# A change to a kernel

A Trainium2 kernel in Tile for eight cores. Each change is traced through the code before it is run; then its result is given, and at the end why.

## The reference

~~~python
import numpy as np
import jax
import jax.numpy as jnp
def _softmax(x, axis=-1):
    return jax.nn.softmax(x, axis=axis)
def _gelu(x):
    return jax.nn.gelu(x, approximate=True)
def _silu(x):
    return jax.nn.silu(x)
def _sigmoid(x):
    return jax.nn.sigmoid(x)
def _layernorm(x, axis=-1, eps=1e-05):
    m = jnp.mean(x, axis=axis, keepdims=True)
    v = jnp.var(x, axis=axis, keepdims=True)
    return (x - m) / jnp.sqrt(v + eps)
def _scatter_add(tgt, idx, src, axis=0):
    return tgt.at[idx].add(src)
def _segment_sum(src, seg, n):
    return jax.ops.segment_sum(src, seg, n)
kernel_name = 'mk_seq_postln_d1_jaxref_r4_e854fa'
def setup_float32(seed: int=0):
    np.random.seed(seed)
    _w = jnp.asarray
    def _L0_attn_setup():
        import jax, jax.numpy as jnp
        import numpy as np
        B, S, D = (2, 512, 256)
        H = 16
        HD = D // H
        def _rope_tables(seq_len, head_dim, dtype):
            pos = jnp.arange(seq_len, dtype=dtype)
            inv = jnp.power(10000.0, -2.0 * jnp.arange(head_dim // 2, dtype=dtype) / head_dim)
            ang = pos[:, None] * inv[None, :]
            cos_pos = jnp.repeat(jnp.cos(ang), 2, axis=-1)
            sin_pos = jnp.repeat(jnp.sin(ang), 2, axis=-1)
            return (cos_pos, sin_pos)
        def _rotate_half_interleaved(x):
            x2 = jnp.stack([-x[..., 1::2], x[..., 0::2]], axis=-1)
            return x2.reshape(x.shape)
        key = jax.random.key(0)
        ks = jax.random.split(key, 4)
        scale = 1.0 / np.sqrt(D)
        return {'hidden_states': jax.random.normal(ks[0], (B, S, D), jnp.float32), 'Wq': jax.random.normal(ks[1], (D, D), jnp.float32) * scale, 'bq': jnp.zeros((D,), jnp.float32), 'Wk': jax.random.normal(ks[2], (D, D), jnp.float32) * scale, 'bk': jnp.zeros((D,), jnp.float32), 'Wv': jax.random.normal(ks[3], (D, D), jnp.float32) * scale, 'bv': jnp.zeros((D,), jnp.float32)}
    _L0_attn_in = _L0_attn_setup()
    def _L0_ffn_setup():
        import jax, jax.numpy as jnp
        import numpy as np
        DIM = 256
        def _reference_tuple_inner(x, W_r, W_k, W_v, mu_r, mu_k):
            B, T, C = x.shape
            x_prev = jnp.concatenate([jnp.zeros((B, 1, C), x.dtype), x[:, :-1, :]], axis=1)
            xr = mu_r * x + (1.0 - mu_r) * x_prev
            xk = mu_k * x + (1.0 - mu_k) * x_prev
            r = jax.nn.sigmoid(jnp.einsum('btc,dc->btd', xr, W_r))
            k = jnp.einsum('btc,dc->btd', xk, W_k)
            k_act = jnp.square(jax.nn.relu(k))
            out = r * jnp.einsum('btc,dc->btd', k_act, W_v)
            new_state = x[:, -1, :]
            return (out, new_state)
        key = jax.random.key(0)
        ks = jax.random.split(key, 6)
        B, T, C = (8, 512, DIM)
        x = jax.random.normal(ks[0], (B, T, C), dtype=jnp.float32)
        s = 1.0 / np.sqrt(C)
        W_r = jax.random.uniform(ks[1], (C, C), jnp.float32, -s, s)
        W_k = jax.random.uniform(ks[2], (C, C), jnp.float32, -s, s)
        W_v = jax.random.uniform(ks[3], (C, C), jnp.float32, -s, s)
        mu_r = jax.random.uniform(ks[4], (C,), jnp.float32)
        mu_k = jax.random.uniform(ks[5], (C,), jnp.float32)
        return {'x': x, 'W_r': W_r, 'W_k': W_k, 'W_v': W_v, 'mu_r': mu_r, 'mu_k': mu_k}
    _L0_ffn_in = _L0_ffn_setup()
    _d = {'L0_attn_hidden_states': _L0_attn_in['hidden_states'], 'L0_attn_Wq': _L0_attn_in['Wq'], 'L0_attn_bq': _L0_attn_in['bq'], 'L0_attn_Wk': _L0_attn_in['Wk'], 'L0_attn_bk': _L0_attn_in['bk'], 'L0_attn_Wv': _L0_attn_in['Wv'], 'L0_attn_bv': _L0_attn_in['bv'], 'L0_ffn_W_r': _L0_ffn_in['W_r'], 'L0_ffn_W_k': _L0_ffn_in['W_k'], 'L0_ffn_W_v': _L0_ffn_in['W_v'], 'L0_ffn_mu_r': _L0_ffn_in['mu_r'], 'L0_ffn_mu_k': _L0_ffn_in['mu_k']}
    _x0 = _d['L0_attn_hidden_states']
    _d['L0_attn_hidden_states'] = jax.random.normal(jax.random.fold_in(jax.random.key(0), 1), (2, 2048, 256), dtype=_x0.dtype)
    del _x0
    return _d
def reference_float32(L0_attn_hidden_states, L0_attn_Wq, L0_attn_bq, L0_attn_Wk, L0_attn_bk, L0_attn_Wv, L0_attn_bv, L0_ffn_W_r, L0_ffn_W_k, L0_ffn_W_v, L0_ffn_mu_r, L0_ffn_mu_k):
    def _L0_attn_ref(hidden_states, Wq, bq, Wk, bk, Wv, bv):
        import jax, jax.numpy as jnp
        import numpy as np
        B, S, D = (2, 512, 256)
        H = 16
        HD = D // H
        def _rope_tables(seq_len, head_dim, dtype):
            pos = jnp.arange(seq_len, dtype=dtype)
            inv = jnp.power(10000.0, -2.0 * jnp.arange(head_dim // 2, dtype=dtype) / head_dim)
            ang = pos[:, None] * inv[None, :]
            cos_pos = jnp.repeat(jnp.cos(ang), 2, axis=-1)
            sin_pos = jnp.repeat(jnp.sin(ang), 2, axis=-1)
            return (cos_pos, sin_pos)
        def _rotate_half_interleaved(x):
            x2 = jnp.stack([-x[..., 1::2], x[..., 0::2]], axis=-1)
            return x2.reshape(x.shape)
        b, s, d = hidden_states.shape
        q = hidden_states @ Wq + bq
        k = hidden_states @ Wk + bk
        v = hidden_states @ Wv + bv
        q = q.reshape(b, s, H, HD).transpose(0, 2, 1, 3)
        k = k.reshape(b, s, H, HD).transpose(0, 2, 1, 3)
        v = v.reshape(b, s, H, HD).transpose(0, 2, 1, 3)
        cos_pos, sin_pos = _rope_tables(s, HD, hidden_states.dtype)
        q = q * cos_pos + _rotate_half_interleaved(q) * sin_pos
        k = k * cos_pos + _rotate_half_interleaved(k) * sin_pos
        scores = jnp.einsum('bhqd,bhkd->bhqk', q, k) / jnp.sqrt(jnp.asarray(HD, hidden_states.dtype))
        probs = jax.nn.softmax(scores, axis=-1)
        ctx = jnp.einsum('bhqk,bhkd->bhqd', probs, v)
        ctx = ctx.transpose(0, 2, 1, 3).reshape(b, s, d)
        return ctx
    def _L0_ffn_ref(x, W_r, W_k, W_v, mu_r, mu_k):
        import jax, jax.numpy as jnp
        import numpy as np
        DIM = 256
        def _reference_tuple_inner(x, W_r, W_k, W_v, mu_r, mu_k):
            B, T, C = x.shape
            x_prev = jnp.concatenate([jnp.zeros((B, 1, C), x.dtype), x[:, :-1, :]], axis=1)
            xr = mu_r * x + (1.0 - mu_r) * x_prev
            xk = mu_k * x + (1.0 - mu_k) * x_prev
            r = jax.nn.sigmoid(jnp.einsum('btc,dc->btd', xr, W_r))
            k = jnp.einsum('btc,dc->btd', xk, W_k)
            k_act = jnp.square(jax.nn.relu(k))
            out = r * jnp.einsum('btc,dc->btd', k_act, W_v)
            new_state = x[:, -1, :]
            return (out, new_state)
        return _reference_tuple_inner(x, W_r, W_k, W_v, mu_r, mu_k)[0]
    x = L0_attn_hidden_states
    x = _layernorm(x + _L0_attn_ref(x, L0_attn_Wq, L0_attn_bq, L0_attn_Wk, L0_attn_bk, L0_attn_Wv, L0_attn_bv), axis=-1)
    x = _layernorm(x + _L0_ffn_ref(x, L0_ffn_W_r, L0_ffn_W_k, L0_ffn_W_v, L0_ffn_mu_r, L0_ffn_mu_k), axis=-1)
    return x
_drawn_inputs = setup_float32
def setup_float32(seed=0):
    import zlib
    import numpy as np
    out = dict(_drawn_inputs(seed))
    spreads = {'L0_attn_bq': (0.0, 0.8), 'L0_attn_bk': (0.0, 0.8), 'L0_attn_bv': (0.0, 0.1)}
    factors = {'L0_ffn_W_r': 3.17, 'L0_ffn_mu_r': 6.415}
    for name, (base, spread) in spreads.items():
        noise = np.random.default_rng([zlib.crc32(name.encode()), seed]).standard_normal(out[name].shape)
        drawn = base * np.exp(spread * noise) if base else spread * noise
        out[name] = jnp.asarray(drawn.astype(out[name].dtype))
    for name, factor in factors.items():
        out[name] = (out[name] * factor).astype(out[name].dtype)
    return out
def setup_inputs():
    return {k: jnp.asarray(v).astype(jnp.bfloat16) for k, v in setup_float32(0).items()}
def reference(**inputs):
    out = reference_float32(**{k: v.astype(jnp.float32) for k, v in inputs.items()})
    return jax.tree.map(lambda v: v.astype(jnp.bfloat16), out)
~~~

## The kernel

This version passes the check below. Parts that the changes do not touch are left out, as marked.

~~~python
import contextlib
import numpy as np
import ml_dtypes
import concourse.bass as bass
import concourse.tile as tile
from concourse import mybir
BF = mybir.dt.bfloat16
F32 = mybir.dt.float32
ACT = mybir.ActivationFunctionType
ALU = mybir.AluOpType
GROUPS = [list(range(8))]
S = 2048
D = 256
NA = 386
# ... lines 15 to 23 left out
def _tables():
# ... lines 25 to 31 left out
    ident = np.eye(128, dtype=np.float32)
# ... lines 33 to 38 left out
    return tab, tabe, mask, np.concatenate([ident, dup, perm], axis=1)
def kernel(tc, ins, outs):
# ... lines 41 to 43 left out
    bf = ml_dtypes.bfloat16
    tab_np, tabe_np, mask_np, const_np = _tables()
    tab_d = nc.inline_tensor(tab_np.astype(bf), name="ropetab")
    tabe_d = nc.inline_tensor(tabe_np.astype(bf), name="ropeext")
    mask_d = nc.inline_tensor(mask_np, name="maskx")
    const_d = nc.inline_tensor(const_np.astype(bf), name="constm")
    PE, AC, DV = mybir.EngineType.PE, mybir.EngineType.Activation, mybir.EngineType.DVE
    with contextlib.ExitStack() as st:
# ... lines 52 to 61 stand in the diff
        wq = cp.tile([128, 2, D], BF, name="wq")
        wkk = cp.tile([128, 2, D], BF, name="wkk")
        wv = cp.tile([128, 2, D], BF, name="wv")
        const = cp.tile([128, 384], BF, name="const")
        brow = [cp.tile([64, 4], BF, name=f"brow{i}") for i in range(2)]
        tabe = cp.tile([128, 2], BF, name="tabe")
        maskx = cp.tile([2, 1], F32, name="maskx")
        xe = cp.tile([2, D], BF, name="xe")
        bvb = cp.tile([128, D], BF, name="bvb")
        mu = cp.tile([128, 2, 2], BF, name="mu")
        wf = {n: cp.tile([128, 2, D], BF, name=n) for n in ("W_r", "W_k", "W_v")}
# ... lines 73 to 91 left out
        nc.sync.dma_start(out=xe[0:1, :], in_=x[0][bass.ds(offs[0] + 127, 1), :])
        nc.sync.dma_start(out=xe[1:2, :], in_=x[0][bass.ds(offs[3] + 511, 1), :])
# ... lines 94 to 99 left out
        ident = const[:, 0:128]
# ... lines 101 to 103 left out
        dummy = cp.tile([128, 512], BF, name="dummy")
        vaug = cp.tile([128, 16, 16, 32], BF, name="vaug")
# ... lines 106 to 108 left out
        xeT = cp.tile([128, 2, 2], BF, name="xeT")
# ... lines 110 to 112 left out
        xbv = cp.tile([128, 4, D], F32, name="xbv")
        xbve = cp.tile([2, D], F32, name="xbve")
        mv1 = cp.tile([128, 4, 2], F32, name="mv1")
        rs1 = cp.tile([128, 4], F32, name="rs1")
        mv2 = cp.tile([128, 3, 2], F32, name="mv2")
        rs2 = cp.tile([128, 3], F32, name="rs2")
        def stack(src, dst, eng):
            eng.tensor_copy(out=dst[..., 0:16], in_=src)
            nd = len(src.shape)
            pat = "p a (i two) -> p a i two" if nd == 3 else "p b a (i two) -> p b a i two"
            s2 = src.rearrange(pat, two=2)
            d2 = dst[..., 16:32].rearrange(pat, two=2)
            eng.tensor_copy(out=d2[..., 0], in_=s2[..., 1])
            eng.tensor_copy(out=d2[..., 1], in_=s2[..., 0])
        def stack_w(n, w, eng, g0, g1):
            for h in range(2) if g1 - g0 > 1 else (slice(0, 2),):
                s = w[:, h, 64 * g0 : 64 * g1]
                d = wst[n][:, h, g0:g1, :]
                if isinstance(h, slice):
                    stack(
                        s.rearrange("p h (a e) -> p h a e", e=16),
                        d.rearrange("p h g (a e) -> p h (g a) e", e=32),
                        eng,
                    )
                else:
                    stack(
                        s.rearrange("p (a e) -> p a e", e=16), d.rearrange("p g (a e) -> p (g a) e", e=32), eng
                    )
        nc.gpsimd.memset(vaug[:, 0:4, :, 16:32], 1.0)
        nc.gpsimd.memset(vaug[:, 4:16, :, 16:32], 1.0)
        nc.gpsimd.memset(mv1[:], 1.0)
        stack_w("q", wq, nc.gpsimd, 1, 4)
        stack_w("k", wkk, nc.gpsimd, 1, 4)
        nc.gpsimd.dma_start(out=bvb[:], in_=ins["L0_attn_bv"][None, :].to_broadcast([128, D]))
        for i, n in enumerate(("mu_r", "mu_k")):
            nc.gpsimd.dma_start(out=mu[:, i, :], in_=ins["L0_ffn_" + n].rearrange("(h p) -> p h", p=128))
        for n in ("W_r", "W_k", "W_v"):
            nc.gpsimd.dma_start(out=wf[n][:], in_=ins["L0_ffn_" + n].rearrange("(h p) d -> p h d", p=128))
        for t in (1, 2, 3, 0):
# ... lines 152 to 171 stand in the diff
                for t in range(4):
                    nc.tensor.transpose(
                        ps[:, h, 128 * t : 128 * t + 128], xs[s][:, t, h * 128 : (h + 1) * 128], ident
                    )
            nc.vector.tensor_copy(out=xT[s][:], in_=ps[:])
        def proj_k(g, s, lo, hi):
            ps = mi([128, hi - lo], F32, "kps")
            for h in range(2):
                nc.tensor.matmul(
                    ps[:], lhsT=wst["k"][:, h, g, :], rhs=xT[s][:, h, lo:hi], start=h == 0, stop=h == 1
                )
            nc.vector.scalar_tensor_tensor(
                out=KT[g][s][:, lo:hi],
                in0=ps[:],
                scalar=bcol[:, 4 + g : 5 + g],
                in1=tab[s][:, lo:hi],
                op0=ALU.add,
                op1=ALU.mult,
            )
        qtmp = {}
        def q_first(g, parts, key):
            n = sum(p[1] for p in parts)
            ps = mi([128, n], F32, "qps")
            t = wk.tile([128, n], BF, tag=f"qt{key}", name="qtmp")
            qtmp[g, key] = t
            lo = 0
            for rhs, m, tb in parts:
                for h in range(2):
                    nc.tensor.matmul(
                        ps[:, lo : lo + m], lhsT=wst["q"][:, h, g, :], rhs=rhs(h), start=h == 0, stop=h == 1
                    )
                lo += m
            lo = 0
            for rhs, m, tb in parts:
                nc.vector.scalar_tensor_tensor(
                    out=t[:, lo : lo + m],
                    in0=ps[:, lo : lo + m],
                    scalar=bcol[:, g : g + 1],
                    in1=tb,
                    op0=ALU.add,
                    op1=ALU.mult,
                )
                lo += m
        def q_second(g, key, dst, eng=None):
            t = qtmp[g, key]
            ps = mi([128, t.shape[1]], F32, "qps2")
            nc.tensor.matmul(ps[:], lhsT=dup, rhs=t[:], start=True, stop=True)
            if eng is nc.scalar:
                nc.scalar.copy(out=dst, in_=ps[:])
            else:
                nc.vector.tensor_copy(out=dst, in_=ps[:])
        def qa1(g):
            q_first(
                g,
                [(lambda h: xT[0][:, h, 128:512], 384, tab[0][:, 128:512]), (lambda h: xeT[:, h, :], 2, tabe[:])],
                "A",
            )
        def qa2(g, eng=None):
            q_second(g, "A", QTA[g][:], eng)
        def qb1(gs):
            ps = mi([128, len(gs), 128], F32, "qbps")
            t = wk.tile([128, len(gs), 128], BF, tag=f"qtB{len(gs)}", name="qtmpB", bufs=1)
            qtmp["B", gs] = t
            for i, g in enumerate(gs):
# ... lines 236 to 239 left out
            for i, g in enumerate(gs):
                nc.vector.scalar_tensor_tensor(
# ... lines 242 to 245 left out
                    op0=ALU.add,
                    op1=ALU.mult,
                )
        def qb2(gs, eng=None):
            ps = mi([128, len(gs) * 128], F32, "qbps2")
            nc.tensor.matmul(
                ps[:], lhsT=dup, rhs=qtmp["B", gs][:].rearrange("p g n -> p (g n)"), start=True, stop=True
            )
            o = QTB[:, gs[0] : gs[-1] + 1, :].rearrange("p g n -> p (g n)")
            if eng is nc.scalar:
# ... lines 256 to 258 left out
        vdone = set()
        def proj_v(t2):
            ps = mi([128, 2, 256], F32, "vps")
# ... lines 262 to 271 left out
            nc.vector.tensor_copy(
                out=vaug[:, 2 * t2 : 2 * t2 + 2, :, 0:16], in_=ps[:].rearrange("p i (a e) -> p i a e", e=16)
            )
            vdone.update((2 * t2, 2 * t2 + 1))
        wT = {}
        def ffn_weights(n, i):
            ps = mi([128, 2, 256], BF, "wps")
            for ch in range(2):
                for dh in range(2):
                    nc.tensor.transpose(
                        ps[:, ch, dh * 128 : dh * 128 + 128], wf[n][:, dh, ch * 128 : ch * 128 + 128], ident
# ... lines 283 to 285 left out
            if i is None:
                wT[n] = t
                return
            cur = cp.tile([128, 2, 256], BF, name=n + "cur")
# ... lines 290 to 293 left out
            nc.gpsimd.tensor_scalar(out=muc[:], in0=mu[:, i, :], scalar1=-1.0, scalar2=1.0, op0=ALU.mult, op1=ALU.add)
            for ch in range(2):
                for o, m in ((cur, muf), (prv, muc)):
                    nc.gpsimd.tensor_scalar(
                        out=o[:, ch, :], in0=t[:, ch, :], scalar1=m[:, ch : ch + 1], scalar2=None, op0=ALU.mult
                    )
            wT[n] = (cur, prv)
        ctxT = {}
        hh = {}
        x1s = {}
        x1T = {"A": cp.tile([128, 2, 385], BF, name="x1TA"), "B": cp.tile([128, 2, 129], BF, name="x1TB")}
        def ln_var(dst, var):
# ... lines 306 to 323 stand in the diff
        def pa_bn(idx, r):
            h2 = hh[idx][:r].rearrange("p a e -> p (a e)")
            bn = wk.tile([128, 6], F32, tag="bn", name="bn")
            nc.vector.bn_stats(out=bn[:r, :], in_=h2)
            nc.vector.bn_aggr(out=mv1[:r, idx, :], in_=bn[:r, :])
        def norm1(idx, r, eng):
            x1 = wk.tile([128, D], BF, tag=f"x1{idx}", name=f"x1{idx}", bufs=1)
            x1s[idx] = x1
            eng.tensor_scalar(
                out=x1[:r, :],
                in0=hh[idx][:r].rearrange("p a e -> p (a e)"),
                scalar1=mv1[:r, idx, 0:1],
                scalar2=rs1[:r, idx : idx + 1],
                op0=ALU.subtract,
                op1=ALU.mult,
            )
        def norm_ext():
# ... lines 341 to 410 stand in the diff
        eB = cp.tile([128, 8, D], BF, name="eB")
        def gather(src, dst):
            with tc.collective(replica_groups=GROUPS, shared_outs=[dst], sems=1) as cc:
                (recv,) = cc.sems
                inc = cc.remote_dma_broadcast_einops(dst, src, remote_sem=recv, repeat="R p f -> S p R f")
                cc.wait_inc(recv, inc, acquire=[dst])
        ov = out.rearrange("b (c t p) d -> p (b c) t d", c=4, t=4, p=128)
        W = {"A": NA, "B": 128}
        groups = [[[("B", 0, k, h) for k in ks] for h in range(3)] for ks in ((0,), (1, 2, 3))]
        banks = [[("B", 0, k, 3) for k in range(4)]]
        banks += [[("A", g, k, h)] for g in range(4) for k in range(16) for h in range(4)]
        a_end = 2 + (len(banks) - 1) // 3
        groups += [banks[i : i + 3] for i in range(0, len(banks), 3)]
        banks = [
            [("B", g, k, h) for k in range(k0, k0 + 4)]
            for g in range(4)
# ... lines 427 to 443 stand in the diff
                    if u >= len(units):
                        continue
                    blk, g, k, h = units[u]
                    n = W[blk]
                    p = slice(32 * h, 32 * h + 32)
                    s, t = divmod(k, 4)
                    nc.tensor.matmul(
                        sc[:, b, u * n : u * n + n],
                        lhsT=KT[g][s][p, t * 128 : t * 128 + 128],
                        rhs=QTA[g][p, :] if blk == "A" else QTB[p, g, :],
# ... lines 454 to 456 left out
        def expo(i):
            if i < 3:
                pt = cp.tile([128, 3, 512], BF, name=f"ptx{i}")
            else:
                pt = pp.tile([128, 3, 512], BF, tag="pt", name="pt")
            pts[i] = pt
            b = 0
            while b < len(groups[i]):
                w = len(groups[i][b]) * W[groups[i][b][0][0]]
                e = b
                while e < len(groups[i]) and len(groups[i][e]) * W[groups[i][e][0][0]] == w:
                    e += 1
                nc.scalar.activation(out=pt[:, b:e, 0:w], in_=scs[i][:, b:e, 0:w], func=ACT.Exp, scale=0.25)
                b = e
        pend = []
        def av_add(i):
            for u in range(4):
# ... lines 474 to 508 stand in the diff
            m = g1 - g0
            ps = mi([128, m, 128], BF, "cpsB")
            for g in range(g0, g1):
                nc.tensor.transpose(ps[:, g - g0, :], ctxT["B", g][:], ident)
            v = ps[:].rearrange("p g (a e) -> p (g a) e", e=32)
            rd = wk.tile([128, 4 * m], F32, tag=f"rdB{i}", name="rd", bufs=1)
            nc.vector.reciprocal(out=rd[:], in_=v[:, :, 16])
            o = hb[:, 4 * g0 : 4 * g1, :]
            nc.vector.tensor_tensor(
                out=o, in0=v[:, :, 0:16], in1=rd[:].unsqueeze(2).to_broadcast([128, 4 * m, 16]), op=ALU.mult
            )
            o2 = o.rearrange("p a e -> p (a e)")
            nc.vector.tensor_tensor(out=o2, in0=o2, in1=xbv[:, 0, 64 * g0 : 64 * g1], op=ALU.add)
            nc.vector.bn_stats(out=bnb[:, i, :], in_=o2)
        feed, pre = {}, {}
        def at(slot, *fns):
            feed.setdefault(slot, []).extend(fns)
        def act(slot, *fns):
            pre.setdefault(slot, []).extend(fns)
# ... lines 528 to 536 left out
        for i, f in enumerate(early):
            at(2 + i, f)
        AV0 = 2 + len(early)
        at(AV0 - 1, end_early)
        later = []
        for g in range(1, 4):
            later += [lambda g=g: qa1(g), lambda g=g: qa2(g)] + [K(g, s) for s in range(4)]
        later += [lambda: qb1((1, 2, 3)), lambda: qb2((1, 2, 3))]
        for n, i in (("W_r", 0), ("W_k", 1), ("W_v", None)):
            later.append(lambda n=n, i=i: ffn_weights(n, i))
        for i, f in enumerate(later):
# ... lines 548 to 591 stand in the diff
            stack_w("q", wq, nc.vector, 0, 1)
# ... lines 593 to 605 stand in the diff
                        p0[:, 1 + i, 0:128], lhsT=wst[n][:, h, 0, :], rhs=xT[0][:, h, 0:128], start=h == 0, stop=h == 1
                    )
                nc.tensor.matmul(bps[:, 4 * i : 4 * i + 4], lhsT=perm, rhs=brow[i][:], start=True, stop=True)
                nc.vector.tensor_copy(out=bcol[:, 4 * i : 4 * i + 4], in_=bps[:, 4 * i : 4 * i + 4])
            qb0 = cp.tile([128, 128], BF, name="qb0")
            for o, b, c in ((qb0[:], 1, 0), (KT[0][0][:, 0:128], 2, 4)):
                nc.vector.scalar_tensor_tensor(
                    out=o,
                    in0=p0[:, b, 0:128],
                    scalar=bcol[:, c : c + 1],
                    in1=tab[0][:, 0:128],
                    op0=ALU.add,
                    op1=ALU.mult,
                )
            for h in range(2):
                for t in range(1, 4):
# ... lines 622 to 642 stand in the diff
                    f()
# ... lines 644 to 656 stand in the diff
            nc.vector.bn_aggr(out=mvb[:], in_=bnb[:].rearrange("p a b -> p (a b)"))
            ln_var(rsb[:], mvb[:, 1:2])
            ln_rs(rsb[:])
# ... lines 660 to 681 stand in the diff
~~~

## The check

Each version is built for the chip and then run in the instruction-level simulator with its race detector on. The run must end, and the outputs must be finite and agree with the reference within bounds. A version can fail by a data race, a semaphore race, a deadlock, NaN or inf, wrong values, a read of memory that it has not written, or a refusal by the build. The simulator fills memory that was never written with NaN and refuses most reads of bytes that still belong to an earlier tile. Tile gives a tile its slot at its first write; tiles of one tag take their slots in the order in which the code first writes them, while other ready work may be reordered; a deadlock over slots is found when the kernel is built.

## Change 1, to the kernel above

~~~diff
--- before.py
+++ after.py
@@ -52,10 +52,9 @@
         cp = st.enter_context(tc.sbuf_pool(name="cp", bufs=1))
         pp = st.enter_context(tc.sbuf_pool(name="pp", bufs=18))
         wk = st.enter_context(tc.sbuf_pool(name="wk", bufs=2))
+        ps_sc = st.enter_context(tc.psum_pool(name="ps_sc", bufs=2))
         ps_av = st.enter_context(tc.psum_pool(name="ps_av", bufs=1))
         ps_mi = st.enter_context(tc.psum_pool(name="ps_mi", bufs=1))
-        first_sc = st.enter_context(contextlib.ExitStack())
-        ps_sc = first_sc.enter_context(tc.psum_pool(name="ps_sc", bufs=2))
         pid = nc.sync.partition_id()
         xs = [cp.tile([128, 4, D], BF, name=f"xs{s}") for s in range(4)]
         tab = [cp.tile([128, 512], BF, name=f"tab{s}") for s in range(4)]
@@ -152,20 +151,15 @@
             nc.gpsimd.tensor_add(out=xbv[:, t, :], in0=xs[0][:, t, :], in1=bvb[:])
         nc.gpsimd.tensor_add(out=xbve[:], in0=xe[:], in1=bvb[0:2, :])
         spare = [None]
-        extra = []
         def mi(shape, dt, name):
-            if extra:
-                extra.append(extra.pop(0))
-                if extra[-1] is not None:
-                    return extra[-1].tile(shape, dt, tag="m2", name=name)
             if spare[0]:
                 spare[0] *= -1
                 if spare[0] > 0:
                     return ps_av.tile(shape, dt, tag="av", name=name)
             return ps_mi.tile(shape, dt, tag="mi", name=name)
-        def warm(ps, n, w=512):
+        def warm(ps, n, w=512, start=True):
             for _ in range(n):
-                nc.tensor.matmul(ps[:, 0:w], lhsT=dummy[:, 0:128], rhs=dummy[:, 0:w], start=True, stop=True)
+                nc.tensor.matmul(ps[:, 0:w], lhsT=dummy[:, 0:128], rhs=dummy[:, 0:w], start=start, stop=True)
         def transpose_slab(s):
             ps = mi([128, 2, 512], BF, "tps")
             for h in range(2):
@@ -306,18 +300,22 @@
             nc.scalar.activation(out=dst, in_=var, func=ACT.Ln, bias=eps[: dst.shape[0], :])
         def ln_rs(dst):
             nc.scalar.activation(out=dst, in_=dst, func=ACT.Exp, scale=-0.5)
-        def pa_t(lo, r, idx):
-            ps = mi([128, 4, 128], BF, "cps")
-            for g in range(4):
-                nc.tensor.transpose(ps[:r, g, :], ctxT["A", g][:, lo : lo + r], ident)
-            v = ps[:r].rearrange("p g (a e) -> p (g a) e", e=32)
-            rd = wk.tile([128, 16], F32, tag="rd", name="rd")
-            nc.vector.reciprocal(out=rd[:r, :], in_=v[:, :, 16])
-            t = wk.tile([128, 16, 16], F32, tag=f"hh{idx}", name=f"hh{idx}", bufs=1)
-            hh[idx] = t
-            nc.vector.tensor_tensor(
-                out=t[:r], in0=v[:, :, 0:16], in1=rd[:r, :].unsqueeze(2).to_broadcast([r, 16, 16]), op=ALU.mult
-            )
+        def pa_t(parts):
+            ps = mi([128, len(parts), 512], BF, "cps")
+            for i, (lo, r, idx) in enumerate(parts):
+                for g in range(4):
+                    nc.tensor.transpose(
+                        ps[:r, i, 128 * g : 128 * g + 128], ctxT["A", g][:, lo : lo + r], ident
+                    )
+            for i, (lo, r, idx) in enumerate(parts):
+                v = ps[:r, i, :].rearrange("p (a e) -> p a e", e=32)
+                rd = wk.tile([128, 16], F32, tag="rd", name="rd")
+                nc.vector.reciprocal(out=rd[:r, :], in_=v[:, :, 16])
+                t = wk.tile([128, 16, 16], F32, tag=f"hh{idx}", name=f"hh{idx}", bufs=1)
+                hh[idx] = t
+                nc.vector.tensor_tensor(
+                    out=t[:r], in0=v[:, :, 0:16], in1=rd[:r, :].unsqueeze(2).to_broadcast([r, 16, 16]), op=ALU.mult
+                )
         def pa_add(idx, r, resid, eng):
             h2 = hh[idx][:r].rearrange("p a e -> p (a e)")
             eng.tensor_tensor(out=h2, in0=h2, in1=resid, op=ALU.add)
@@ -341,70 +339,75 @@
             norm1(3, 2, nc.vector)
             x1 = x1s[3]
             nc.vector.tensor_scalar(out=x1[0:2, :], in0=x1[0:2, :], scalar1=maskx[:], scalar2=None, op0=ALU.mult)
-        def px_ext():
-            x1 = x1s[3]
-            ps = mi([128, 2, 2], BF, "xps")
-            for h in range(2):
-                nc.tensor.transpose(ps[:, h, :], x1[0:2, h * 128 : h * 128 + 128], ident[0:2, 0:2])
-            nc.vector.tensor_copy(out=x1T["A"][:, :, 0:1], in_=ps[:, :, 0:1])
-            nc.vector.tensor_copy(out=x1T["B"][:, :, 0:1], in_=ps[:, :, 1:2])
-        def px(blk, j, x1):
+        def px_a():
+            ps = mi([128, 2, 386], BF, "xps")
+            for h in range(2):
+                c = slice(h * 128, h * 128 + 128)
+                nc.tensor.transpose(ps[:, h, 384:386], x1s[3][0:2, c], ident[0:2, 0:2])
+                for j in range(3):
+                    nc.tensor.transpose(ps[:, h, 128 * j : 128 * j + 128], x1s[j][:, c], ident)
+            nc.vector.tensor_copy(out=x1T["A"][:, :, 1:385], in_=ps[:, :, 0:384])
+            nc.vector.tensor_copy(out=x1T["A"][:, :, 0:1], in_=ps[:, :, 384:385])
+            nc.vector.tensor_copy(out=x1T["B"][:, :, 0:1], in_=ps[:, :, 385:386])
+        def px_b(x1):
             ps = mi([128, 2, 128], BF, "xps")
             for h in range(2):
                 nc.tensor.transpose(ps[:, h, :], x1[:, h * 128 : h * 128 + 128], ident)
-            nc.vector.tensor_copy(out=x1T[blk][:, :, 1 + 128 * j : 129 + 128 * j], in_=ps[:])
+            nc.vector.tensor_copy(out=x1T["B"][:, :, 1:129], in_=ps[:])
         def mixed(blk, j, n):
             xt = x1T[blk]
             return [(wT[n][0], h, xt[:, h, 1 + 128 * j : 129 + 128 * j]) for h in range(2)] + [
                 (wT[n][1], h, xt[:, h, 128 * j : 128 * j + 128]) for h in range(2)
             ]
-        rps, es, kps, krs, kas, ys = {}, {}, {}, {}, {}, {}
-        def r_mm(blk, j):
-            ps = mi([128, 256], F32, "rps")
+        def r_mm(ps, blk, j):
             for i, (w, h, a) in enumerate(mixed(blk, j, "W_r")):
-                nc.tensor.matmul(ps[:], lhsT=a, rhs=w[:, h, :], start=i == 0, stop=i == 3)
-            rps[blk, j] = ps
-        def r_exp(blk, j):
-            e = wk.tile([128, D], F32, tag=f"e{j}", name="e", bufs=1)
-            nc.scalar.activation(out=e[:], in_=rps[blk, j][:], func=ACT.Exp, scale=-1.0)
-            es[blk, j] = e
-        def r_add(blk, j, eng):
-            e = es[blk, j]
-            eng.tensor_scalar(out=e[:], in0=e[:], scalar1=1e30, scalar2=1.0, op0=ALU.min, op1=ALU.add)
-        def r_rec(blk, j, i):
-            e = es[blk, j][:, 128 * i : 128 * i + 128]
-            nc.vector.reciprocal(out=e, in_=e)
-        def k_mm(blk, j):
-            ps = mi([128, 2, 128], F32, "kps2")
+                nc.tensor.matmul(ps, lhsT=a, rhs=w[:, h, :], start=i == 0, stop=i == 3)
+        def k_mm(ps, blk, j):
             for dh in range(2):
                 for i, (w, h, a) in enumerate(mixed(blk, j, "W_k")):
                     nc.tensor.matmul(
-                        ps[:, dh, :], lhsT=w[:, h, dh * 128 : dh * 128 + 128], rhs=a, start=i == 0, stop=i == 3
-                    )
-            kr = wk.tile([128, 2, 128], BF, tag=f"kr{j}", name="kr", bufs=1)
-            nc.vector.tensor_scalar(out=kr[:], in0=ps[:], scalar1=0.0, scalar2=None, op0=ALU.max)
-            krs[blk, j] = kr
-        def k_sq(blk, j, eng):
-            ka = wk.tile([128, 2, 128], BF, tag=f"ka{j}", name="ka", bufs=1)
-            kr = krs[blk, j]
-            eng.tensor_tensor(out=ka[:], in0=kr[:], in1=kr[:], op=ALU.mult)
-            kas[blk, j] = ka
-        def v_mm(blk, j):
-            ps = mi([128, 256], F32, "vps2")
-            for h in range(2):
-                nc.tensor.matmul(ps[:], lhsT=kas[blk, j][:, h, :], rhs=wT["W_v"][:, h, :], start=h == 0, stop=h == 1)
-            y = wk.tile([128, D], F32, tag=f"y{blk}{j}", name=f"y{blk}{j}", bufs=1)
-            ys[blk, j] = y
-            nc.vector.tensor_tensor(out=y[:], in0=ps[:], in1=es[blk, j][:], op=ALU.mult)
-        def y_add(blk, j, x1, eng):
-            y = ys[blk, j]
-            eng.tensor_tensor(out=y[:], in0=y[:], in1=x1[:], op=ALU.add)
-        def y_bn(blk, j, mv):
+                        ps[:, 128 * dh : 128 * dh + 128],
+                        lhsT=w[:, h, dh * 128 : dh * 128 + 128],
+                        rhs=a,
+                        start=i == 0,
+                        stop=i == 3,
+                    )
+        def v_mm(ps, ka):
+            for h in range(2):
+                nc.tensor.matmul(
+                    ps, lhsT=ka[:, 128 * h : 128 * h + 128], rhs=wT["W_v"][:, h, :], start=h == 0, stop=h == 1
+                )
+        def add_bn(y, x1, mv, eng):
+            eng.tensor_tensor(out=y, in0=y, in1=x1[:], op=ALU.add)
             bn = wk.tile([128, 6], F32, tag="bn", name="bn")
-            nc.vector.bn_stats(out=bn[:], in_=ys[blk, j][:])
-            nc.vector.bn_aggr(out=mv, in_=bn[:])
+            return lambda: (nc.vector.bn_stats(out=bn[:], in_=y), nc.vector.bn_aggr(out=mv, in_=bn[:]))
+        eR = cp.tile([128, 3, D], F32, name="eR")
+        kR = cp.tile([128, 3, D], BF, name="kR")
+        kA = cp.tile([128, 3, D], BF, name="kA")
+        yT = cp.tile([128, 3, D], F32, name="yT")
+        bank = {}
+        def get(key, dt=F32):
+            bank[key] = mi([128, 2, 256], dt, key)
+        def sig_exp(key, i0, i1, j0):
+            nc.scalar.activation(
+                out=eR[:, j0 : j0 + i1 - i0, :], in_=bank[key][:, i0:i1, :], func=ACT.Exp, scale=-1.0
+            )
+        def sig_add(j0, j1):
+            e = eR[:, j0:j1, :]
+            nc.vector.tensor_scalar(out=e, in0=e, scalar1=1e30, scalar2=1.0, op0=ALU.min, op1=ALU.add)
+        def sig_rec(j, i):
+            e = eR[:, j, 128 * i : 128 * i + 128]
+            nc.vector.reciprocal(out=e, in_=e)
+        def relu(key, i0, i1, j0):
+            nc.vector.tensor_scalar(
+                out=kR[:, j0 : j0 + i1 - i0, :], in0=bank[key][:, i0:i1, :], scalar1=0.0, scalar2=None, op0=ALU.max
+            )
+        def square(j, eng):
+            eng.tensor_tensor(out=kA[:, j, :], in0=kR[:, j, :], in1=kR[:, j, :], op=ALU.mult)
+        def gate(key, i, j):
+            nc.vector.tensor_tensor(out=yT[:, j, :], in0=bank[key][:, i, :], in1=eR[:, j, :], op=ALU.mult)
         def final_norm(dst, y, mv, rs, eng):
-            eng.tensor_scalar(out=dst, in0=y[:], scalar1=mv, scalar2=rs, op0=ALU.subtract, op1=ALU.mult)
+            eng.tensor_scalar(out=dst, in0=y, scalar1=mv, scalar2=rs, op0=ALU.subtract, op1=ALU.mult)
         yA = cp.tile([128, 3, D], BF, name="yA")
         yB = cp.tile([128, D], BF, name="yB")
         eA = cp.tile([128, 8, 3, D], BF, name="eA")
@@ -427,17 +430,11 @@
             for k0 in range(4 if g == 0 else 0, 16, 4)
             for h in range(4)
         ]
-        groups += [banks[i : i + 2] for i in range(0, len(banks), 2)]
-        banked = {"sc": ps_sc}
+        groups += [banks[i : i + 3] for i in range(0, len(banks), 3)]
         scs, pts, avs = {}, {}, {}
         avB = []
         def scores(i):
-            if i == a_end + 1:
-                first_sc.close()
-                banked["sc"] = st.enter_context(tc.psum_pool(name="ps_s2", bufs=2))
-                m2 = st.enter_context(tc.psum_pool(name="ps_m2", bufs=2))
-                extra.extend([None, m2, m2])
-            sc = banked["sc"].tile([128, 3 if i <= a_end else 2, 512], F32, tag="sc", name="sc")
+            sc = ps_sc.tile([128, 3, 512], F32, tag="sc", name="sc")
             scs[i] = sc
             for u in range(4):
                 for b, units in enumerate(groups[i]):
@@ -474,35 +471,47 @@
                 for b, units in enumerate(groups[i]):
                     if u < len(units):
                         pend.append((units[u], i, b, u))
-            pend.sort(key=lambda q: q[0][:2])
-        def av_burst(cap=99):
+            pend.sort(key=lambda q: q[0] if q[0][0] == "B" else q[0][:2])
+        def idle(n):
+            g = pend[0][0][1] if pend else 0
+            if pend and pend[0][0][0] == "B" and pend[0][0][2] > 0:
+                for _ in range(n):
+                    nc.tensor.matmul(
+                        avs["B", g], lhsT=dummy[:, 0:128], rhs=dummy[:, 0:128], start=False, stop=False
+                    )
+        def av_burst(last=False):
             if not pend:
                 return
             cur = pend[0][0][:2]
             if cur[0] == "B" and ("A", 3) not in ctxT:
                 return
-            cap *= 4 if cur[0] == "B" else 1
-            while pend and cap and pend[0][0][:2] == cur and pend[0][0][2] in vdone:
-                (blk, g, k, h), gi, b, u = pend.pop(0)
-                cap -= 1
-                n = W[blk]
-                if blk == "A" and (blk, g) not in avs:
-                    avs[blk, g] = ps_av.tile([128, n], F32, tag="av", name="av")
-                if blk == "B":
-                    if not avB:
-                        avB.append(ps_av.tile([128, 4, 128], F32, tag="av", name="avB"))
-                    avs[blk, g] = avB[0][:, g, :]
-                nc.tensor.matmul(
-                    avs[blk, g][32 * h : 32 * h + 32, :],
-                    lhsT=vaug[:, k, 4 * g + h, :],
-                    rhs=pts[gi][:, b, u * n : u * n + n],
-                    start=k == 0,
-                    stop=k == 15,
-                )
-                if k == 15 and h == 3:
-                    t = cp.tile([128, n], BF, name=f"ctxT{blk}{g}")
-                    nc.vector.tensor_copy(out=t[:], in_=avs[blk, g][:])
-                    ctxT[blk, g] = t
+            left = 6 if cur[0] == "A" else 16
+            busy = True if cur[0] == "A" else None
+            while pend and left and pend[0][0][:2] == cur and pend[0][0][2] in vdone:
+                if cur[0] == "B" and not last and [q[0][2:] for q in pend[:4]] != [(pend[0][0][2], h) for h in range(4)]:
+                    break
+                for (blk, g, k, h), gi, b, u in [pend.pop(0) for _ in range(4 if cur[0] == "B" else 1)]:
+                    left -= 1
+                    n = W[blk]
+                    if blk == "A" and (blk, g) not in avs:
+                        avs[blk, g] = ps_av.tile([128, n], F32, tag="av", name="av")
+                    if blk == "B":
+                        if not avB:
+                            avB.append(ps_av.tile([128, 4, 128], F32, tag="av", name="avB"))
+                        avs[blk, g] = avB[0][:, g % 2, :]
+                    nc.tensor.matmul(
+                        avs[blk, g][32 * h : 32 * h + 32, :],
+                        lhsT=vaug[:, k, 4 * g + h, :],
+                        rhs=pts[gi][:, b, u * n : u * n + n],
+                        start=k == 0,
+                        stop=k == 15,
+                    )
+                    if k == 15 and h == 3:
+                        t = cp.tile([128, n], BF, name=f"ctxT{blk}{g}")
+                        nc.vector.tensor_copy(out=t[:], in_=avs[blk, g][:])
+                        ctxT[blk, g] = t
+                        busy = True
+            return busy
         hb = cp.tile([128, 16, 16], F32, name="hb")
         bnb = cp.tile([128, 2, 6], F32, name="bnb")
         def pb(g0, g1, i):
@@ -548,44 +557,49 @@
             at(AV0 + 1 + 2 * i, f)
         Z = a_end + 1
         VE, PO = nc.vector, nc.gpsimd
-        at(Z + 1, lambda: pa_t(384, 2, 3), lambda: pa_add(3, 2, xbve[:], PO))
+        T_A = [(384, 2, 3), (0, 128, 0), (128, 128, 1), (256, 128, 2)]
+        at(Z + 1, lambda: pa_t(T_A[:2]), lambda: pa_add(3, 2, xbve[:], PO), lambda: pa_add(0, 128, xbv[:, 1, :], PO))
+        at(Z + 2, lambda: pa_t(T_A[2:]))
+        for j in (1, 2):
+            at(Z + 2, lambda j=j: pa_add(j, 128, xbv[:, j + 1, :], PO))
+        at(Z + 2, lambda: pa_bn(3, 2))
+        at(Z + 3, lambda: pa_bn(0, 128))
+        at(Z + 4, lambda: pa_bn(1, 128), lambda: pa_bn(2, 128))
+        act(Z + 6, lambda: ln_var(rs1[:], mv1[:, :, 1]))
+        act(Z + 7, lambda: ln_rs(rs1[:]))
+        at(Z + 7, norm_ext)
         for j in range(3):
-            at(Z + 1 + j, lambda j=j: pa_t(128 * j, 128, j), lambda j=j: pa_add(j, 128, xbv[:, j + 1, :], PO))
-        at(Z + 2, lambda: pa_bn(3, 2))
-        for j in range(3):
-            at(Z + 3 + j, lambda j=j: pa_bn(j, 128))
-        act(Z + 7, lambda: ln_var(rs1[:], mv1[:, :, 1]))
-        act(Z + 8, lambda: ln_rs(rs1[:]))
-        at(Z + 8, norm_ext)
-        for j in range(3):
-            at(Z + 8, lambda j=j: norm1(j, 128, VE))
-        at(Z + 10, px_ext, lambda: px("A", 0, x1s[0]))
-        at(Z + 11, lambda: px("A", 1, x1s[1]), lambda: px("A", 2, x1s[2]))
-        at(Z + 12, lambda: r_mm("A", 0))
-        at(Z + 13, lambda: r_mm("A", 1), lambda: k_mm("A", 0), lambda: k_sq("A", 0, PO))
-        act(Z + 14, lambda: r_exp("A", 0))
-        at(Z + 14, lambda: r_add("A", 0, VE), lambda: r_rec("A", 0, 0))
-        at(Z + 14, lambda: r_mm("A", 2))
-        act(Z + 15, lambda: r_exp("A", 1))
-        at(Z + 15, lambda: k_mm("A", 1), lambda: k_sq("A", 1, PO), lambda: r_rec("A", 0, 1))
-        act(Z + 16, lambda: r_exp("A", 2))
-        at(Z + 16, lambda: k_mm("A", 2), lambda: k_sq("A", 2, PO))
-        at(Z + 16, lambda: r_add("A", 1, VE), lambda: r_rec("A", 1, 0))
-        at(Z + 18, lambda: v_mm("A", 0), lambda: y_add("A", 0, x1s[0], PO), lambda: r_rec("A", 1, 1))
-        at(Z + 19, lambda: v_mm("A", 1), lambda: y_add("A", 1, x1s[1], PO), lambda: y_bn("A", 0, mv2[:, 0, :]))
-        at(Z + 19, lambda: r_add("A", 2, VE), lambda: r_rec("A", 2, 0), lambda: r_rec("A", 2, 1))
-        at(Z + 20, lambda: v_mm("A", 2), lambda: y_add("A", 2, x1s[2], PO), lambda: y_bn("A", 1, mv2[:, 1, :]))
-        at(Z + 22, lambda: y_bn("A", 2, mv2[:, 2, :]))
-        act(Z + 25, lambda: ln_var(rs2[:], mv2[:, :, 1]))
-        act(Z + 26, lambda: ln_rs(rs2[:]))
+            at(Z + 7, lambda j=j: norm1(j, 128, VE))
+        at(Z + 9, px_a)
+        at(Z + 10, lambda: get("r01"), lambda: r_mm(bank["r01"][:, 0, :], "A", 0))
+        at(Z + 11, lambda: r_mm(bank["r01"][:, 1, :], "A", 1))
+        act(Z + 12, lambda: sig_exp("r01", 0, 2, 0))
+        at(Z + 12, lambda: sig_add(0, 2), lambda: sig_rec(0, 0), lambda: sig_rec(0, 1))
+        at(Z + 12, lambda: get("k01"), lambda: k_mm(bank["k01"][:, 0, :], "A", 0))
+        at(Z + 13, lambda: k_mm(bank["k01"][:, 1, :], "A", 1), lambda: relu("k01", 0, 2, 0))
+        at(Z + 13, lambda: square(0, PO), lambda: square(1, PO), lambda: sig_rec(1, 0), lambda: sig_rec(1, 1))
+        at(Z + 14, lambda: get("rk"), lambda: r_mm(bank["rk"][:, 0, :], "A", 2))
+        at(Z + 15, lambda: k_mm(bank["rk"][:, 1, :], "A", 2), lambda: relu("rk", 1, 2, 2), lambda: square(2, PO))
+        act(Z + 16, lambda: sig_exp("rk", 0, 1, 2))
+        at(Z + 16, lambda: get("v01"), lambda: v_mm(bank["v01"][:, 0, :], kA[:, 0, :]))
+        at(Z + 16, lambda: v_mm(bank["v01"][:, 1, :], kA[:, 1, :]), lambda: gate("v01", 0, 0), lambda: gate("v01", 1, 1))
+        bns = []
+        for j in range(2):
+            at(Z + 16, lambda j=j: bns.append(add_bn(yT[:, j, :], x1s[j], mv2[:, j, :], PO)))
+        at(Z + 16, lambda: sig_add(2, 3), lambda: sig_rec(2, 0), lambda: sig_rec(2, 1))
+        at(Z + 17, lambda: get("v2"), lambda: v_mm(bank["v2"][:, 0, :], kA[:, 2, :]), lambda: gate("v2", 0, 2))
+        at(Z + 17, lambda: bns.append(add_bn(yT[:, 2, :], x1s[2], mv2[:, 2, :], VE)), lambda: bns[0](), lambda: bns[1]())
+        at(Z + 17, lambda: bns[2]())
+        act(Z + 18, lambda: ln_var(rs2[:], mv2[:, :, 1]))
+        act(Z + 19, lambda: ln_rs(rs2[:]))
         def finish_a():
             for j in range(3):
-                final_norm(yA[:, j, :], ys["A", j], mv2[:, j, 0:1], rs2[:, j : j + 1], VE)
+                final_norm(yA[:, j, :], yT[:, j, :], mv2[:, j, 0:1], rs2[:, j : j + 1], VE)
             gather(yA[:].rearrange("p t d -> p (t d)"), eA[:].rearrange("p r t d -> p r (t d)"))
             for t in range(3):
                 nc.sync.dma_start(out=ov[:, :, t + 1, :], in_=eA[:, :, t, :])
-        at(Z + 26, finish_a)
-        at(Z + 28, lambda: pb(0, 3, 0))
+        at(Z + 18, lambda: pb(0, 3, 0))
+        at(Z + 19, finish_a)
         with tc.manual_schedule(engines={PE, AC, DV}):
             nc.vector.memset(dummy[:], 0.0)
             nc.vector.memset(eps[:], 1e-5)
@@ -593,13 +607,13 @@
             stack_w("k", wkk, nc.vector, 0, 1)
             p0 = ps_sc.tile([128, 3, 512], F32, tag="sc", name="p0")
             p1 = ps_sc.tile([128, 3, 1024], BF, tag="sc", name="p1")
-            warm(p1[:, 0, :].bitcast(F32), 8)
+            warm(p1[:, 0, :].bitcast(F32), 7)
             tv = p0[:, 0, 0:128].bitcast(BF).rearrange("p (h n) -> p h n", h=2)
             for h in range(2):
                 nc.tensor.transpose(tv[:, h, :], xs[0][:, 0, h * 128 : (h + 1) * 128], ident)
             nc.vector.tensor_copy(out=xT[0][:, :, 0:128], in_=tv)
             warm(p1[:, 0, :].bitcast(F32), 1)
-            bps = ps_av.tile([128, 8], F32, tag="av", name="bps")
+            bps = ps_av.tile([128, 512], F32, tag="av", name="bps")
             for i, n in ((0, "q"), (1, "k")):
                 for h in range(2):
                     nc.tensor.matmul(
@@ -622,21 +636,23 @@
                     nc.tensor.transpose(
                         p1[:, h, 128 * t : 128 * t + 128], xs[0][:, t, h * 128 : (h + 1) * 128], ident
                     )
+            for h in range(2):
+                nc.tensor.transpose(p1[:, 2, 2 * h : 2 * h + 2], xe[:, h * 128 : (h + 1) * 128], ident[0:2, 0:2])
             qp = ps_mi.tile([128, 128], F32, tag="mi", name="qp")
             nc.tensor.matmul(qp[:], lhsT=dup, rhs=qb0[:], start=True, stop=True)
             nc.scalar.copy(out=QTB[:, 0, :], in_=qp[:])
             for h in range(2):
                 nc.vector.tensor_copy(out=xT[0][:, h, 128:512], in_=p1[:, h, 128:512])
+            nc.vector.tensor_copy(out=xeT[:].rearrange("p h n -> p (h n)"), in_=p1[:, 2, 0:4])
+            warm(bps, 1)
             scores(0)
-            for h in range(2):
-                nc.tensor.transpose(p1[:, 2, 2 * h : 2 * h + 2], xe[:, h * 128 : (h + 1) * 128], ident[0:2, 0:2])
+            warm(bps, 2)
+            expo(0)
             spare[0] = -1
+            qa1(0)
             proj_k(0, 0, 128, 512)
-            nc.vector.tensor_copy(out=xeT[:].rearrange("p h n -> p (h n)"), in_=p1[:, 2, 0:4])
-            qa1(0)
-            expo(0)
+            qa2(0, nc.scalar)
             scores(1)
-            qa2(0)
             av_add(0)
             for i in range(1, len(groups)):
                 for f in pre.get(i, ()):
@@ -644,13 +660,14 @@
                 expo(i)
                 if i + 1 < len(groups):
                     scores(i + 1)
-                if i > AV0:
-                    av_burst(6)
+                busy = i <= AV0 or av_burst()
                 av_add(i)
                 for f in feed.get(i, ()):
                     f()
+                if busy is None:
+                    idle(0)
             while pend:
-                av_burst()
+                av_burst(True)
             pb(3, 4, 1)
             mvb = cp.tile([128, 2], F32, name="mvb")
             rsb = cp.tile([128, 1], F32, name="rsb")
@@ -660,22 +677,29 @@
             x1b = cp.tile([128, D], BF, name="x1b")
             h2 = hb[:].rearrange("p a e -> p (a e)")
             final_norm(x1b[:], h2, mvb[:, 0:1], rsb[:], VE)
-            px("B", 0, x1b)
-            r_mm("B", 0)
-            r_exp("B", 0)
-            e = es["B", 0]
+            px_b(x1b)
+            p0 = ps_sc.tile([128, 3, 512], F32, tag="sc", name="pr")
+            p1 = ps_sc.tile([128, 3, 512], F32, tag="sc", name="pk")
+            e = cp.tile([128, D], F32, name="eB1")
+            kr = cp.tile([128, D], BF, name="krB")
+            ka = cp.tile([128, D], BF, name="kaB")
+            y = cp.tile([128, D], F32, name="yB1")
+            r_mm(p0[:, 0, 0:256], "B", 0)
+            nc.scalar.activation(out=e[:], in_=p0[:, 0, 0:256], func=ACT.Exp, scale=-1.0)
             VE.tensor_scalar(out=e[:], in0=e[:], scalar1=1e18, scalar2=None, op0=ALU.min)
             nc.scalar.activation(out=e[:], in_=e[:], func=ACT.Ln, bias=1.0)
             nc.scalar.activation(out=e[:], in_=e[:], func=ACT.Exp, scale=-1.0)
-            k_mm("B", 0)
-            k_sq("B", 0, VE)
+            k_mm(p1[:, 0, 0:256], "B", 0)
+            VE.tensor_scalar(out=kr[:], in0=p1[:, 0, 0:256], scalar1=0.0, scalar2=None, op0=ALU.max)
+            VE.tensor_tensor(out=ka[:], in0=kr[:], in1=kr[:], op=ALU.mult)
             mvc = cp.tile([128, 2], F32, name="mvc")
             rsc = cp.tile([128, 1], F32, name="rsc")
-            v_mm("B", 0)
-            y_add("B", 0, x1b, VE)
-            y_bn("B", 0, mvc[:])
+            pv = mi([128, 256], F32, "pv")
+            v_mm(pv[:], ka)
+            VE.tensor_tensor(out=y[:], in0=pv[:], in1=e[:], op=ALU.mult)
+            add_bn(y[:], x1b, mvc[:], VE)()
             ln_var(rsc[:], mvc[:, 1:2])
             ln_rs(rsc[:])
-            final_norm(yB[:], ys["B", 0], mvc[:, 0:1], rsc[:], VE)
+            final_norm(yB[:], y[:], mvc[:, 0:1], rsc[:], VE)
         gather(yB[:], eB[:])
         nc.sync.dma_start(out=ov[:, :, 0, :], in_=eB[:])
~~~

### Trace

1. Hunks in order.
- Pools: `ps_sc` (bufs 2) now lives for the whole kernel; the close and re-open at `a_end + 1` is gone.
- `mi` loses `extra`; `warm` gains `start`.
- `pa_t` takes parts and fills one [128, n, 512] bf16 tile.
- `px_a`/`px_b` replace `px_ext`/`px`. The FFN helpers become `r_mm`, `k_mm`, `v_mm`, `sig_*`, `relu`, `square`, `gate` and `add_bn`, over `eR`, `kR`, `kA`, `yT` and a dict `bank`.
- B score groups take three banks; `scores` always draws [128, 3, 512].
- `pend` sort key, `idle` and `av_burst` change; avB columns become `g % 2`.
- The slot timetable is rewritten, ending at Z+19.
- Prologue: `bps` widens to 512 columns, `xe` transposes move earlier, `qa1` precedes `proj_k`, `qa2` copies on ScalarE.
- Tail: block B uses `p0`/`p1` from `ps_sc` and `pv` from `mi`.

2. PSUM space. A `sc` tile is 3 × 512 × 4 = 6144 bytes, three banks, and two make six. `av` and `mi` add one bank each, which is eight. The Trainium skill's PSUM page gives eight 2 KiB banks per partition. Every `mi` tile fits one: `cps` 2 × 512 × 2 = 2048 bytes, `xps` 2 × 386 × 2 = 1544, `bank` tiles 2048. The sum is exact.

3. SBUF growth. New `cp` tiles: 3072 + 1536 + 1536 + 3072, plus 1024 + 512 + 512 + 1024 for block B, 12 KiB. The removed tags `e`, `kr`, `ka`, `y` held about 10 KiB. Growth is about 2 KiB; the full total cannot be formed from the printed lines.

4. Do all slots still fire? `banks` holds 1 + 256 entries, so `a_end` = 2 + 256 // 3 = 87 and Z = 88. B banks: 12 for g=0 and 48 for the rest, 60 in all, so 20 groups, indices 88 to 107, and `len(groups)` = 108. The last slot, Z+19, is 107, the last trip. `finish_a` is issued there, after `act(Z + 19, ...)` has issued `ln_rs(rs2[:])` on the same trip.

5. Is `ctxT["B", 2]` there when `pb(0, 3, 0)` runs at trip 106? A units arrive three per trip and leave at six, so block A has caught up long before unless AV0, partly unprinted, is very large; trip 88 takes the last two. `("A", 3)` enters `ctxT` at trip 88 and B starts at trip 89.
- Trip 89: sixteen units, k=0..3 with all four heads, come from the early groups.
- At trip t, 3(t−88) later banks have been added; four banks make one sixteen-unit chunk. Trip 90: six banks, k=4..7 goes. Trips 91 and 92 take the next two; g=0 ends at 92.
- Trip 93: fifteen banks, still three chunks. The front is (0,0),(0,1),(0,2),(1,0), the comparison fails and the loop breaks.
- Trips 94, 95, 96 and 98 finish g=1; trips 99, 100, 102 and 103 finish g=2.
- So `ctxT["B", 2]` exists three trips before 106. Trips 104, 106 and 107 begin g=3; `av_burst(True)` empties the rest.
Pops in fours stay whole, since 256 units leave in quads.

6. Does `avB[0][:, g % 2, :]` corrupt a sum? Groups 0 and 2 share columns 0..127, 1 and 3 share 128..255. A `start` clears the bits of the whole bank on the quadrants written, so an unfinished group there would lose its sum. Sorting by (g, k, h) drains g before g+1: the last banks of g and the first of g+1 may arrive in one `av_add`, but the sort puts g in front. Each head writes its own quadrant, and `start=k == 0` occurs once per head. By the time g=1 starts, all heads of g=0 have had k=15. The copy to `ctxT["B", 0]` is issued before g=2 writes those columns, and Tile orders write after read in the tile. The reuse is sound.

7. Can `idle` disturb an accumulation? Its matmuls have `start=False` into a live column, which with non-zero count adds zeros from `dummy`. The only call is `idle(0)`, so nothing is issued. The return value is also safe: `busy` is None on an early return and merely reaches that call.

8. With one `mi` slot, does some bank tile outlive the next one's first write? `r01`: written Z+10, Z+11; read by `sig_exp` in the pre list of Z+12, before `k01` is first written in the feed of Z+12. `k01`: last read by `relu` at Z+13; `rk` is first written at Z+14. `rk`: read by `relu` at Z+15 and by `sig_exp` in pre Z+16; `v01` follows in feed Z+16. Both gates of `v01` precede `v2` at Z+17, and `v2`'s gate precedes `pb` at Z+18. Each wait points to work earlier in the fixed engine orders, so no cycle forms. Two halves of one bank are accumulated one after the other, never interleaved.

9. The tag `bn` has two slots, yet three tiles are requested before any is written. Slots come at the first write: `bns[0]` writes and aggregates bn0, then `bns[1]`, then `bns[2]`. bn2 takes bn0's slot after its aggregate. That matches the order of the calls.

10. Data before use in the FFN. `sig_rec(0, ...)` at Z+12 and `sig_rec(1, ...)` at Z+13 precede the gates at Z+16; `sig_add(2, 3)` and its reciprocals at Z+16 precede `gate("v2", 0, 2)`. Squares on GpSimd touch only SBUF. `mv1` comes from slots up to Z+4, `ln_var` runs at Z+6, `ln_rs` before the Z+7 norms, and `px_a` at Z+9 follows.

11. `px_a` alignment. The second half starts at byte 772 and its extension columns at 1540; both are multiples of four, with even runs. The PSUM page says a two-byte transpose writes aligned word pairs, and bf16 reads may begin at any even byte, so column 385 is readable. `x1T["A"]` gets 0 and 1..384, `x1T["B"]` gets 0 and, from `px_b`, 1..128. All 385 and 129 columns are covered.

12. `pa_t` with r=2 writes `ps[:2, 0, :]` and reads only those two partitions. The first call pairs idx 3 and 0, the second 1 and 2; all of `hh` is set before `pa_bn`.

13. Prologue. `xeT` is copied from `p1` before `qa1(0)` reads it, and `p1` is freed before `scores(1)`. `warm(bps, 1)` and `warm(bps, 2)` overwrite `bps` only after both `bcol` copies read it. `spare` gives `qa1` the av slot, `proj_k` mi, `qa2` av; the second av use needs only the `scalar_tensor_tensor` reads of `qa1`, earlier on VectorE. `expo(0)` on ScalarE precedes the `qa2` copy and depends only on `scores(0)`. The end of `spare` lies in the unprinted `end_early`.

14. Tail. `pr` and `pk` take the two `sc` slots after the last `expo`; `e`, `kr`, `ka`, `y` are each written before read. The Ln/Exp chain still forms 1/(1+e).

15. Weighing: no fault was found on the printed lines. The riskiest access is the reuse of avB columns by `g % 2`, closed by the sort key together with the copy to `ctxT` at `k == 15 and h == 3`. Next is the trip count for `pb(0, 3, 0)`, closed with three trips to spare. The forecast is a pass, with residual doubt over unprinted lines.

Verdict before the run: it passes the check (chance of passing: 88 in 100).

### Result

The version passed the check.

## Why change 1 passed

A near version gave wrong values:

~~~text
AssertionError: relative error 8.660277e-01 > 2e-2
assert 0.8660276723161577 < 0.02
~~~

From that version to this one:

~~~diff
--- before.py
+++ after.py
@@ -591,6 +591,6 @@
         at(Z + 17, lambda: bns.append(add_bn(yT[:, 2, :], x1s[2], mv2[:, 2, :], VE)), lambda: bns[0](), lambda: bns[1]())
         at(Z + 17, lambda: bns[2]())
-        act(Z + 19, lambda: ln_var(rs2[:], mv2[:, :, 1]))
-        act(Z + 20, lambda: ln_rs(rs2[:]))
+        act(Z + 18, lambda: ln_var(rs2[:], mv2[:, :, 1]))
+        act(Z + 19, lambda: ln_rs(rs2[:]))
         def finish_a():
             for j in range(3):
@@ -600,5 +600,5 @@
                 nc.sync.dma_start(out=ov[:, :, t + 1, :], in_=eA[:, :, t, :])
         at(Z + 18, lambda: pb(0, 3, 0))
-        at(Z + 20, finish_a)
+        at(Z + 19, finish_a)
         with tc.manual_schedule(engines={PE, AC, DV}):
             nc.vector.memset(dummy[:], 0.0)
@@ -666,5 +666,5 @@
                     f()
                 if busy is None:
-                    idle(4)
+                    idle(0)
             while pend:
                 av_burst(True)
~~~

The change shortens the timetable to its very end. `a_end` = 2 + 256 // 3 = 87, so Z = 88; the 60 block-B banks in threes give 20 groups, 88 to 107, and `for i in range(1, len(groups))` ends at 107. `feed.get(i, ())` and `pre.get(i, ())` silently skip any slot past that. The passing line `at(Z + 19, finish_a)` lands on 107, the last trip, with `act(Z + 19, ...)` running `ln_rs` just before it in the same trip.

The near version put `finish_a` and `ln_rs` at Z + 20 = 108, a trip that does not exist. `finish_a` holds the block-A normalisation, its gather and the stores to `ov[:, :, t + 1, :]`, three of the four row tiles. The message gives relative error 0.8660277; the square root of 3/4 is 0.8660254, which is what three quarters of the output left at zero would give if the check takes a ratio of norms, since every row is layer-normalised to about the same norm. The check's formula and the output's starting value are not printed and the message does not name those rows, so that reading of the number is likely; that `finish_a` is never called in the near version is certain from the printed loop. `idle(4)` only adds products of the zeroed `dummy`, so it is unlikely to matter; it was not run apart. The rule comes from the code: a slot key at or above `len(groups)` is never called.

Before this change the banks went in pairs, 30 groups to index 117, so the old last slot, Z + 28 = 116, was inside.

On a chip. No chip run of this version is shown, and a pass in the simulator leaves that open.

The trace in hindsight. The forecast was right. Step 4 decided it: it counted 108 groups and placed Z+19 on trip 107, the last trip, where `finish_a` runs with `ln_rs` ahead of it. The recount of step 5 (group 2 of block B drained at trip 103, `pb(0, 3, 0)` at 106) holds. Step 5 rested partly on the unprinted `early` list behind AV0, and step 13 on the unprinted `end_early`; step 3 could not form the SBUF total. The pass settles those doubts for the build and the simulator only. The ranking in step 15 put the `g % 2` reuse first, while the thinnest margin was the zero trips to spare in step 4.

To carry over. When a change regroups work and so shortens a loop that drives a slot table through `get(i, ())`, recount the number of trips and check that the largest slot key, the final stores above all, is still reached.
